# A change to a kernel

A Trainium2 kernel in Tile. Each change is traced through the code before it is run; then its result is given, and at the end why.

## The inputs

From the reference program:

~~~python
kernel_name = 'mk_gnn_preln_d4_gnn_r16_9c8155'
~~~

The reference program's inputs, by name, type and shape:

~~~text
x: float32 [3125, 64]
src: int32 [100000]
dst: int32 [100000]
edge_attr_64: float32 [100000, 64]
L0_gnn_W: float32 [8, 64, 64]
L0_gnn_a: float32 [8, 128, 1]
L0_gnn_merge_kernel: float32 [512, 64]
L1_gnn_w1_l: float32 [64, 64]
L1_gnn_b1: float32 [64]
L1_gnn_w1_r: float32 [64, 64]
L1_gnn_w2_l: float32 [64, 64]
L1_gnn_b2: float32 [64]
L1_gnn_w2_r: float32 [64, 64]
L2_gnn_W: float32 [64, 128]
L2_gnn_b: float32 [64]
L3_gnn_W_att: float32 [64, 512]
L3_gnn_att_src: float32 [8, 64]
L3_gnn_att_dst: float32 [8, 64]
L3_gnn_bias_att: float32 [64]
L3_gnn_W1: float32 [64, 128]
L3_gnn_b1: float32 [128]
L3_gnn_W2: float32 [128, 64]
L3_gnn_b2: float32 [64]
L3_gnn_ln1_g: float32 [64]
L3_gnn_ln1_b: float32 [64]
L3_gnn_ln2_g: float32 [64]
L3_gnn_ln2_b: float32 [64]
~~~

## The kernel

This version passes the check below. Parts that the changes do not touch are left out, as marked.

~~~python
from contextlib import ExitStack, contextmanager
import concourse.bass as bass
import concourse.tile as tile
from concourse import mybir
F32 = mybir.dt.float32
BF = mybir.dt.bfloat16
F8 = mybir.dt.float8e4
I16 = mybir.dt.int16
I32 = mybir.dt.int32
AF = mybir.ActivationFunctionType
ALU = mybir.AluOpType
AX = mybir.AxisListType
PSUM = bass.MemoryType.PSUM
DRAM = bass.MemoryType.DRAM
N, E, D, H = 3125, 100000, 64, 8
P = 128
# ... lines 17 to 28 left out
class Nodes:
# ... lines 30 to 32 left out
    def scope(self, bufs=2):
        with self.tc.tile_pool(name="n_work", reuse_waits="tile", bufs=1) as self.work, \
                self.tc.tile_pool(name="n_psum", reuse_waits="tile", bufs=bufs, space=PSUM) as self.psum:
# ... lines 36 to 132 left out
    def ln(self, out, X, relu=False, g=None, b=None, work=None):
        nc = self.nc
        n = X.shape[1]
        work = work or self.work
# ... lines 137 to 139 left out
        nc.vector.tensor_tensor(out, X, s[:, :, None].to_broadcast([P, n, D]), ALU.subtract)
# ... lines 141 to 155 left out
        for b0 in range(0, NB, 4):
# ... lines 157 to 165 left out
        for b0 in range(0, blocks, step):
# ... lines 167 to 220 left out
class General:
    def __init__(self, tc, nodes, ins, out, ctx):
        self.tc, self.nc, self.nd, self.ins, self.out = tc, tc.nc, nodes, ins, out
        nc = self.nc
        self.pool = ctx.enter_context(tc.tile_pool(name="g_pool", reuse_waits="tile", bufs=1))
        self.work = ctx.enter_context(tc.tile_pool(name="g_work", reuse_waits="tile", bufs=2))
        self.dr = ctx.enter_context(tc.tile_pool(name="g_dram", bufs=1, space=DRAM))
        self.psum = ctx.enter_context(tc.tile_pool(name="g_psum", reuse_waits="tile", bufs=1, space=PSUM))
# ... lines 229 to 233 left out
    def ids(self, key, t, f32=False):
        nc = self.nc
        k = self.work.tile([P, TJ], I32, name="g_i" + key)
        nc.sync.dma_start(k, self.ins[key][:, bass.ds(t, TJ)])
# ... lines 238 to 247 left out
    def aggregate(self, tab, gkey, okey, att, width, done):
        nc, tc, work = self.nc, self.tc, self.work
        nc.gpsimd.iota(self.iob, pattern=[[1, P]], base=0, channel_multiplier=0,
                       allow_small_or_imprecise_dtypes=True)
        with tc.For_i(0, NP, P) as b:
# ... lines 253 to 255 left out
            with tc.For_i(0, NT, TJ) as t:
# ... lines 257 to 261 left out
                elif att == "edge":
                    at = work.tile([P, TJ, D], F32, name="g_ae")
                    nc.sync.dma_start(at.rearrange("p (c j) f -> p c (j f)", j=K),
                                      self.ins["e"][bass.ds(t * P, CE), :].rearrange("(c p j) f -> p c (j f)", p=P, j=K))
# ... lines 266 to 291 left out
            done(b, acc)
            nc.vector.tensor_scalar(self.iob, self.iob, float(P), None, ALU.add)
    def attention(self, tab, sub):
        nc, work = self.nc, self.work
        k = 3 if sub else 2
        with self.tc.For_i(0, NT, TJ) as t:
# ... lines 298 to 307 left out
            if sub:
                nc.vector.tensor_tensor(z, z, gd[:, :, 2 * H:], ALU.subtract)
# ... lines 310 to 320 left out
    def maxima(self, init, out):
        nc, work = self.nc, self.work
# ... lines 323 to 325 left out
        with self.tc.For_i(0, NP, P) as b:
            nc.sync.dma_start(m, init[bass.ds(b, P), :])
            with self.tc.For_i(0, P, 1) as t:
                db = work.tile([P, NT], I32, name="g_db")
                nc.sync.dma_start(db, self.ins["dst"][bass.ds(t, 1), :].to_broadcast([P, NT]))
# ... lines 331 to 343 left out
    def run(self):
        nc, nd, dr, pool, work = self.nc, self.nd, self.dr, self.pool, self.work
# ... lines 346 to 353 left out
        nc.sync.dma_start(X, rows(self.ins["x"]))
# ... lines 355 to 421 left out
        nc.vector.tensor_tensor(self_a, self_a, m, ALU.subtract)
# ... lines 423 to 462 left out
class Fast:
    def __init__(self, tc, nodes, ins, out, pool, dbg=None):
        self.tc, self.nc, self.nd, self.ins, self.out, self.pool = tc, tc.nc, nodes, ins, out, pool
# ... lines 466 to 491 left out
    def first_edge(self, work, dn, nb):
# ... lines 493 to 504 left out
        for i in range(nb):
            g = work.tile([P, P], I32, name="fe_g", bufs=2)
            self.gather(g, self.ins["dnat"], ki[:, i:i + 1])
# ... lines 508 to 514 left out
    def setup(self, work, psum):
        nc, pool = self.nc, self.pool
        frow_i = work.tile([P, NT + 1], I32, name="frow_i")[:, :NT]
        nc.sync.dma_start(frow_i, self.ins["dfirst"].to_broadcast([P, NT]))
        sd = work.tile([P, NT + 8, 2], I32, name="sd")
        nc.scalar.dma_start(sd[:, :NT, :], self.ins["sd"][:EP].rearrange("(p j) o -> p j o", p=P))
        nc.scalar.dma_start(sd[:, NT:, :], self.ins["sd"][EP:].rearrange("(p j) o -> p j o", p=P))
# ... lines 522 to 548 left out
        nc.vector.tensor_tensor(dif, rr[:, 1:WIN + 1], rr[:, :WIN], ALU.subtract)
# ... lines 550 to 552 left out
        d1 = self.ins["sd"]
# ... lines 554 to 557 left out
    def late_setup(self, work, pool):
        nc = self.nc
        fr = work.tile([P, NT], I32, name="frow_i2")
        nc.sync.dma_start(fr, self.ins["dfirst"].to_broadcast([P, NT]))
# ... lines 562 to 570 left out
        nc.vector.tensor_tensor(base, dn, base, ALU.subtract)
# ... lines 572 to 577 left out
        nc.vector.scalar_tensor_tensor(self.left, self.row2, float(P // LW), r, ALU.mult, ALU.subtract)
        bad = work.tile([P, NT], F32, name="fe_s")
        di = work.tile([P, NT], I32, name="di")
        nc.sync.dma_start(di, self.ins["dst"])
# ... lines 582 to 585 left out
        nc.vector.tensor_tensor(self.drel, self.drel, bad, ALU.subtract)
# ... lines 587 to 589 left out
        nc.sync.dma_start(d3, self.ins["dst3"])
# ... lines 591 to 593 left out
        nc.vector.tensor_tensor(l0, bad, self.frow, ALU.subtract)
        dx = work.tile([P, NT], I32, name="frow_i2")
        nc.sync.dma_start(dx, self.ins["dnext3"])
# ... lines 597 to 604 left out
        nc.sync.dma_start(dc, self.ins["dnat"].rearrange("(a q) e -> q a e", q=112))
# ... lines 606 to 608 left out
        nc.vector.tensor_tensor(rp[:, :, 0, :], df, df[:, :, 0:1].to_broadcast([112, 7, P]), ALU.subtract)
# ... lines 610 to 621 left out
        for key, D1 in (("scjp", self.srcD), ("snat", self.src3D)):
            dc2 = work.tile([112, 7, P], I32, name="dc")
            nc.sync.dma_start(dc2, self.ins[key].rearrange("(a q) p -> q a p", q=112))
# ... lines 625 to 628 left out
        nc.sync.dma_start(self.sidx, self.ins["src"])
        self.sidx3 = pool.tile([P, NT], I32, name="sidx3")
        nc.sync.dma_start(self.sidx3, self.ins["src3"])
# ... lines 632 to 640 left out
        nc, work = self.nc, self.cw
# ... lines 642 to 678 left out
    def clip_lists(self, asd, pool, work, psum):
# ... lines 680 to 693 left out
        nc.vector.tensor_tensor(v, v, q, ALU.subtract)
# ... lines 695 to 782 left out
    def clip_sums(self, h, work, psum, total):
# ... lines 784 to 825 left out
        def d_sub(g):
            F = S[1, g]
            nc.gpsimd.tensor_tensor(F, R.pop((1, g)), F, ALU.subtract)
# ... lines 829 to 871 left out
        def parts():
# ... lines 873 to 875 left out
            for k in range(3):
                nc.vector.tensor_copy(self.cls[:, k, :], cs)
                if k < 2:
                    nc.vector.tensor_tensor(cs, cs, self.cls[:, k, :], ALU.subtract)
# ... lines 880 to 915 left out
    def layer0(self, X, h, ct):
        tc, nc, nd = self.tc, self.nc, self.nd
        with ExitStack() as ctx:
            small = ctx.enter_context(tc.tile_pool(name="l0_small", reuse_waits="tile", bufs=1))
# ... lines 920 to 928 left out
            psum = ctx.enter_context(tc.tile_pool(name="l0_psum", reuse_waits="tile", bufs=1, space=PSUM))
            self.cpsum = psum
            self.turn = False
            self.cw = ctx.enter_context(tc.tile_pool(name="c_work", reuse_waits="tile", bufs=1))
# ... lines 933 to 935 left out
            with nd.scope():
                nd.load_inputs()
                with tc.tile_pool(name="s_work", reuse_waits="tile", bufs=1) as sw:
# ... lines 939 to 966 left out
            acc = ctx.enter_context(tc.tile_pool(name="l0_acc", reuse_waits="tile", bufs=2, space=PSUM))
            work = ctx.enter_context(tc.tile_pool(name="l0_work", reuse_waits="tile", bufs=2))
# ... lines 969 to 1151 left out
            with tc.manual_schedule():
                for b in range(NB + 3):
                    if b < NB:
                        ed = eds.pop(b)
                        key = self.cw.tile([P, nw, WT], F32, name="key", bufs=2)
                        nc.vector.scalar_tensor_tensor(key, ed[:, :, :, 1], float(NB * P * b),
                                                       self.woff.to_broadcast([P, nw, WT]), ALU.subtract, ALU.subtract)
# ... lines 1159 to 1163 left out
                    for i in range(nw):
                        if b + 3 < NB:
                            self.count_fetch(b + 3, i, eds)
                        if b >= 3 and i % 4 == 0:
                            pieces = first_gain(i // 4, b - 3, W[i // 4])
                        if 0 <= b - 2 < NB:
                            if i % 4 == 0:
                                wgt = first_weigh(i // 4, b - 2, W)
                            if i % 2 == 0:
                                next(wgt)
                        def between():
                            if 0 <= b - 2 < NB and i == 0:
                                next(post[b - 2])
                            if 0 <= b - 1 < NB and i % 2:
                                next(post[b - 1])
                            if b >= 3:
                                next(pieces, None)
                        if b < NB:
                            pc = self.count_window(lo, key, i, between)
                            nc.scalar.copy(st[b][:, :, i * CW:(i + 1) * CW], pc.rearrange("p d h -> p h d"))
                        else:
                            between()
            f = self.flag()
            nc.vector.tensor_reduce(f, self.mult, axis=AX.X, op=ALU.max)
            nc.vector.tensor_scalar(f, f, 288.5, None, ALU.is_gt)
            CL = {}
            for u in range(2):
                evacuate(u)
            load_row(2)
            with tc.manual_schedule():
                when = self.clip_sums(h, work, psum, lambda: ACC[2][2][:, 440:441 + D])
                fin, todo = None, [2]
                W = {0: weigh(2, 0)}
                for n in range(2 * NB):
                    u, b = divmod(n + 2 * NB, NB)
                    if b == 3:
                        load_row(u + 1)
                    if n + 1 < 2 * NB:
                        W[n + 1] = weigh(*divmod(n + 1 + 2 * NB, NB))
                    gain(u, b, W.pop(n))
                    for f, a in when.get(n, ()):
                        f(*a)
                    if n == 32:
                        for k in range(2):
                            CL[k] = self.clip_head(k, work)
                    if n >= 33:
                        if fin is None and todo:
                            fin = finish(todo.pop(0), True)
                        if fin is not None and next(fin, self) is self:
                            fin = None
            todo += [3, 0, 1]
            CL[2] = self.clip_head(2, work)
            for u in range(4, 2 * H):
                hd, hf = divmod(u, 2)
                for b in range(NB):
                    gain(u, b, weigh(u, b))
                    if b == 3 and u + 1 < 2 * H:
                        load_row(u + 1)
                    if fin is None and todo:
                        fin = finish(todo.pop(0))
                    if fin is not None and (b % 2 or u < 5) and next(fin, self) is self:
                        fin = None
                if hf and hd + 1 < H:
                    CL[hd + 1] = self.clip_head(hd + 1, work)
                todo.append(u)
            C8 = [ct.tile([P, NB, P], F8, name=f"CT{b}") for b in range(NB)]
            for b in range(NB):
                nc.sync.dma_start(C8[b].rearrange("p h d -> p (h d)"), self.CD[b])
            O = work.tile([P, NB, D], F32, name="w", bufs=4)
            nc.vector.memset(O[D:, NB - 1, :], 0.0)
            close(0)
            for _ in finish(todo.pop()):
                pass
            close(1)
            nc.vector.scalar_tensor_tensor(X, O, 0.2, O, ALU.mult, ALU.max)
            return C8
    def thirds(self, work, xp, h, b0, b1):
        nc = self.nc
        hs, x = h[:, b0:b1, :], xp[:, b0:b1, :]
        r = work.tile([P, b1 - b0, D], F32, name="third_r")
        nc.scalar.copy(x[:, :, :D], hs)
        nc.vector.tensor_tensor(r, hs, x[:, :, :D], ALU.subtract)
        nc.scalar.copy(x[:, :, D:2 * D], r)
        nc.vector.tensor_tensor(r, r, x[:, :, D:2 * D], ALU.subtract)
        nc.scalar.copy(x[:, :, 2 * D:3 * D], r)
    def halves(self, work, xq, h, b0, b1):
        nc = self.nc
        hs, x = h[:, b0:b1, :], xq[:, b0:b1, :]
        r = work.tile([P, b1 - b0, D], F32, name="half_r")
        nc.scalar.copy(x[:, :, :D], hs)
        nc.vector.tensor_tensor(r, hs, x[:, :, :D], ALU.subtract)
        nc.scalar.activation(x[:, :, D:], r, AF.Copy, scale=2048.0)
    def layer1(self, X, h, C8, late):
        tc, nc, nd = self.tc, self.nc, self.nd
        with ExitStack() as ctx:
            pool = ctx.enter_context(tc.tile_pool(name="l1_pool", reuse_waits="tile", bufs=1))
            psum = ctx.enter_context(tc.tile_pool(name="l1_psum", reuse_waits="tile", bufs=2, space=PSUM))
            work = ctx.enter_context(tc.tile_pool(name="l1_work", reuse_waits="tile", bufs=2))
            x0 = pool.tile([P, NB, D], F32, name="x0")
            nc.sync.dma_start(x0, rows(self.ins["x"]))
            xp = [pool.tile([P, NB, 3 * D + 1], BF, name=f"xp{i}") for i in range(2)]
            for t in xp:
                nc.vector.memset(t[:, :, 3 * D:], 1.0)
            for b0 in range(0, NB, 5):
                Xs, hs = X[:, b0:b0 + 5, :], h[:, b0:b0 + 5, :]
                nc.vector.tensor_tensor(Xs, Xs, x0[:, b0:b0 + 5, :], ALU.add)
                nd.ln(hs, Xs, relu=True, work=work)
                self.thirds(work, xp[0], h, b0, b0 + 5)
            if "x1" in self.dbg:
                nc.sync.dma_start(rows(self.dbg["x1"]), X)
            def settle(b0, m, p, last):
                pv, bs = p[:, :m, :], slice(b0, b0 + m)
                if not last:
                    nc.vector.tensor_copy(self.deg[:, bs], pv[:, :, 3 * D])
                    nc.vector.tensor_scalar(self.rdeg[:, bs], pv[:, :, 3 * D], 1.0, None, ALU.max)
                    nc.vector.reciprocal(self.rdeg[:, bs], self.rdeg[:, bs])
                t = work.tile([P, 2, D], F32, name="l1t")[:, :m, :]
                nc.scalar.copy(t, pv[:, :, 2 * D:3 * D])
                nc.vector.tensor_tensor(t, t, pv[:, :, D:2 * D], ALU.add)
                nc.vector.tensor_tensor(t, t, pv[:, :, :D], ALU.add)
                A = work.tile([P, 2, P], F32, name="l1A")
                nc.vector.tensor_tensor(A[:, :m, :D], t, self.rdeg[:, bs, None].to_broadcast([P, m, D]), ALU.mult)
                nc.gpsimd.tensor_copy(A[:, :m, D:], h[:, bs, :])
                pt = psum.tile([P, 2, P], F32, name="l1pt")
                for i in range(m):
                    nc.tensor.transpose(pt[:, i, :], A[:, i, :], nd.ident)
                AT = work.tile([P, 2, P], F32, name="l1AT")
                nc.scalar.copy(AT[:, :m, :], pt[:, :m, :])
                po = psum.tile([P, 2, D], F32, name="l1po")
                for i in range(m):
                    nc.tensor.matmul(po[:, i, :], AT[:, i, :], nd.S2 if last else nd.S1, start=True, stop=True)
                hs, Xs = h[:, bs, :], X[:, bs, :]
                if not last:
                    nc.vector.tensor_tensor(hs, po[:, :m, :], nd.row("g1b1", m), ALU.add)
                    nc.scalar.activation(hs, hs, AF.Relu)
                    self.thirds(work, xp[1], h, b0, b0 + m)
                    return
                nc.vector.tensor_tensor(Xs, Xs, po[:, :m, :], ALU.add)
                nc.vector.tensor_tensor(Xs, Xs, nd.row("g1b2", m), ALU.add)
                nd.ln(hs, Xs, relu=True, work=work)
                nc.sync.dma_start(rows(self.T2)[:, bs, :], hs)
                self.halves(work, self.xq, h, b0, b0 + m)
            for last in range(2):
                todo = None
                for b0 in range(0, NB, 2):
                    m = min(2, NB - b0)
                    if b0 == 8 and not last:
                        with tc.tile_pool(name="ls_work", reuse_waits="tile", bufs=1) as lw:
                            self.late_setup(lw, late)
                    p = psum.tile([P, 2, 256], F32, name="l1p")
                    for b in range(b0, b0 + m):
                        for hi in range(NB):
                            nc.tensor.matmul(p[:, b - b0, :3 * D + 1], C8[b][:, hi, :], xp[last][:, hi, :],
                                             start=hi == 0, stop=hi == NB - 1)
                    if todo is not None:
                        settle(*todo)
                    todo = (b0, m, p, last)
                settle(*todo)
    def picker(self, pool):
        nc, nd = self.nc, self.nd
        self.RU = pool.tile([P, H + D], F32, name="RU")
        nc.vector.tensor_copy(self.RU[:D, :H], nd.U3[:, :H])
        nc.vector.tensor_copy(self.RU[:D, H:], nd.ident[:D, :D])
        nc.sync.dma_start(self.RU[D:], self.RU[:D])
        nc.vector.tensor_scalar(self.RU[D:], self.RU[D:], 1.0 / 2048.0, None, ALU.mult)
        self.sblk = self.iota(pool, [P, NB], F32, "sblk", [[P, NB]], mult=1)
    def pick(self, put, table, g, xq, RM, work, psum):
        nc = self.nc
        sr = work.tile([P, 16 * P], I16, name="pk_s", bufs=2)
        nc.sync.dma_start(sr, table[:, g * 16 * P:(g + 1) * 16 * P].to_broadcast([P, 16 * P]))
        pg = psum.tile([P, 4, 512], F32, name="pk_g")
        for b in range(NB):
            so = work.tile([P, 16 * P], F16, name="pk_o", bufs=3)
            nc.vector.tensor_scalar(so, sr, self.sblk[:, b:b + 1], None, ALU.is_equal)
            for i in range(4):
                nc.tensor.matmul(pg[:, i, :], xq[:, b, :], so[:, i * 512:i * 512 + 512],
                                 start=b == 0, stop=b == NB - 1)
        gT = work.tile([P, 16, P], F32, name="pk_t", bufs=1)
        for i in range(4):
            nc.scalar.copy(gT[:, 4 * i:4 * i + 4, :].rearrange("p t e -> p (t e)"), pg[:, i, :])
        for t0 in range(0, 16, 4):
            px = psum.tile([P, 4, RM.shape[1]], F32, name="pk_x")
            for t in range(4):
                nc.tensor.matmul(px[:, t, :], gT[:, t0 + t, :], RM, start=True, stop=True)
            put(t0, px)
    def layer2(self, X, h):
        tc, nc, nd = self.tc, self.nc, self.nd
        G = 4 * K
        with ExitStack() as ctx:
            pool = ctx.enter_context(tc.tile_pool(name="l2_pool", reuse_waits="tile", bufs=1))
            work = ctx.enter_context(tc.tile_pool(name="l2_work", reuse_waits="tile", bufs=4))
            nw = ctx.enter_context(tc.tile_pool(name="l2_node", reuse_waits="tile", bufs=2))
            psum = ctx.enter_context(tc.tile_pool(name="l2_psum", reuse_waits="tile", bufs=1, space=PSUM))
            zb = pool.tile([P, 512], BF, name="zb")
            nc.vector.memset(zb, 0.0)
            acc = {}
            def pieces(n0, n1):
                n = max(n0, 0)
                n1 = min(n1, NP)
                while n < n1:
                    k, q = divmod(n, 512)
                    m = min(n1 - n, 512 - q)
                    if k not in acc:
                        acc[k] = psum.tile([D, 512], F32, name="l2acc", bufs=2)
                        nc.tensor.matmul(acc[k], zb[:, :D], zb, start=True, stop=False, skip_group_check=True)
                    yield acc[k], q, n - n0, m
                    n += m
            def add(msg, oh, n0):
                for a, q, o, m in pieces(n0, n0 + D):
                    nc.tensor.matmul(a[:, q:q + m], msg, oh[:, o:o + m], start=False, stop=False,
                                     skip_group_check=True)
            def transposed(b0, n, name):
                pt = psum.tile([D, 4, P], F32, name="l2n")
                for i in range(n):
                    nc.tensor.transpose(pt[:, i, :], h[:, b0 + i, :], nd.ident)
                hT = nw.tile([D, 4, P], F32, name=name)
                nc.scalar.copy(hT[:, :n, :], pt[:, :n, :])
                return hT
            def settle(b0, b1):
                n = b1 - b0
                bs = slice(b0, b1)
                hb = nw.tile([D, 4, P], F32, name="hb")
                hf = hb.rearrange("p b e -> p (b e)")
                for a, q, o, m in pieces(P * b0, P * b1):
                    nc.scalar.copy(hf[:, o:o + m], a[:, q:q + m])
                yield
                hT = transposed(b0, n, "hT2")
                yield
                po = psum.tile([P, 2, 4, D], F32, name="l2n")
                for i in range(n):
                    nc.tensor.matmul(po[:, 0, i, :], hT[:, i, :], nd.L2T[:D, :], start=True, stop=True)
                    nc.tensor.matmul(po[:, 1, i, :], hb[:, i, :], nd.L2lo, start=True, stop=True)
                t = nw.tile([P, 4, D], F32, name="l2t")[:, :n, :]
# ... lines 1397 to 1417 left out
            done = 0
            active = None
            for g in range(NT // G):
                gt = work.tile([P, G, D], F32, name="l2g")
                ev = work.tile([P, G // K, K * D], F32, name="l2e")
                nc.sync.dma_start(ev, self.ins["e"][g * G * P:(g + 1) * G * P, :]
# ... lines 1424 to 1441 left out
                while done < len(cuts) - 1 and (2 * cuts[done + 1] <= g or g == NT // G - 1):
                    for _ in active or ():
                        pass
                    active = settle(cuts[done], cuts[done + 1])
                    done += 1
            for _ in active:
                pass
    def layer3(self, X, h):
# ... lines 1450 to 1455 left out
        with ExitStack() as ctx:
            pool = ctx.enter_context(tc.tile_pool(name="l3_pool", reuse_waits="tile", bufs=1))
# ... lines 1458 to 1493 left out
            nc.vector.tensor_tensor(q[:, 3, :], self.deg, self.left, ALU.subtract)
# ... lines 1495 to 1499 left out
            L1, span = [], []
            idx = pool.tile([P, 2, NB], I32, name="idx3")
            for s, (b0, b1) in enumerate(zip(SECT, SECT[1:])):
# ... lines 1503 to 1507 left out
                span.append((g0, g1))
# ... lines 1509 to 1512 left out
            work = ctx.enter_context(tc.tile_pool(name="l3_work", reuse_waits="tile", bufs=2))
            psum = ctx.enter_context(tc.tile_pool(name="l3_psum", reuse_waits="tile", bufs=1, space=PSUM))
# ... lines 1515 to 1526 left out
            def attend(g):
# ... lines 1528 to 1572 left out
                nc.vector.tensor_tensor(wf, lr[:, 0, :], lr[:, 1, :], ALU.subtract)
# ... lines 1574 to 1591 left out
                for (g0, g1), t in zip(span, L1):
# ... lines 1593 to 1622 left out
                nc.vector.tensor_tensor(a, pw[:, :n, :], nd.row("b2", n), ALU.add)
                nc.vector.tensor_tensor(a, a, x1, ALU.add)
                yield
                nd.ln(x1, a, g="ln2_g", b="ln2_b", work=work)
                nc.vector.tensor_tensor(X[:, b0:b1, :], X[:, b0:b1, :], x1, ALU.add)
                nc.sync.dma_start(rows(self.out)[:, b0:b1, :], X[:, b0:b1, :])
            def collect(s):
                b0, b1 = SECT[s], SECT[s + 1]
                n = b1 - b0
                if s < len(SECT) - 2:
                    R = work.tile([P, 6, 2, ROW], F32, name="l3r", bufs=1)
                    R = [R[:, b] for b in range(n)]
                else:
                    R = [work.tile([P, 2, ROW], F32, name="l3g", bufs=6) for b in range(n)]
                for b in range(n):
                    for i in range(2):
                        self.gather(R[b][:, i, :], L1[s], idx[:, i, b0 + b:b0 + b + 1])
                yield
                rv = [r.rearrange("p i (k c) -> p i k c", c=RW) for r in R]
                m = work.tile([P, 3, 6, H], F32, name="m3")[:, :, :n]
                mm = work.tile([P, 6, H], F32, name="mm3")[:, :n]
                dn = work.tile([P, 3, 6, H], F32, name="dn3")[:, :, :n]
                with tc.issue_after(order[-1]) if order else ExitStack():
                    for b in range(n):
                        nc.vector.tensor_copy(m[:, :2, b, :], rv[b][:, :, :, D + 1])
                        nc.vector.tensor_copy(dn[:, :2, b, :], rv[b][:, :, :, D])
                nc.vector.tensor_tensor(m[:, 2], asd[:, b0:b1, :H], asd[:, b0:b1, H:], ALU.add)
                nc.vector.scalar_tensor_tensor(m, m, 0.2, m, ALU.mult, ALU.max)
                nc.vector.tensor_tensor(mm, m[:, 0], m[:, 1], ALU.max)
                nc.vector.tensor_tensor(mm, mm, m[:, 2], ALU.max)
                for i in range(3):
                    nc.vector.tensor_tensor(m[:, i], m[:, i], mm, ALU.subtract)
                nc.scalar.activation(m, m, AF.Exp)
                nc.vector.tensor_tensor(dn[:, :2], dn[:, :2], m[:, :2], ALU.mult)
                nc.vector.tensor_tensor(mm, dn[:, 0], dn[:, 1], ALU.add)
                nc.vector.tensor_tensor(mm, mm, m[:, 2], ALU.add)
                nc.vector.tensor_scalar(mm, mm, 1e-16, None, ALU.add)
                nc.vector.reciprocal(mm, mm)
                for i in range(3):
                    nc.vector.tensor_tensor(m[:, i], m[:, i], mm, ALU.mult)
                yield
                def product(b, av):
                    pt = bank("l3m").rearrange("p (i e) -> p i e", e=P)
                    ak = av[:, 0].rearrange("p (k hh) f -> p k (hh f)", hh=2)
                    for k in range(4):
                        nc.tensor.transpose(pt[:, k, :], ak[:, k, :], nd.ident)
                    aT = work.tile([P, 4, P], F32, name="aT3")
                    nc.scalar.copy(aT, pt)
                    po = bank("pk_x")[:, :D]
                    for k in range(4):
                        nc.tensor.matmul(po, aT[:, k, :], nd.WS3[:, k, :], start=k == 0, stop=k == 3)
                    nc.vector.scalar_tensor_tensor(ao[:, b, :], po, 1.0 / H, nd.rowv["bias_att"], ALU.mult, ALU.add)
                before = None
                for b in range(b0, b1):
                    av = work.tile([P, 3, H, D], F32, name="av3")
                    for i in range(2):
                        nc.vector.tensor_tensor(av[:, i], rv[b - b0][:, i, :, :D],
                                                m[:, i, b - b0, :, None].to_broadcast([P, H, D]), ALU.mult)
                    for k in range(H):
                        nc.scalar.activation(av[:, 2, k, :], h[:, b, :], AF.Copy, scale=m[:, 2, b - b0, k:k + 1])
                    for i in (1, 2):
                        done = nc.vector.tensor_tensor(av[:, 0], av[:, 0], av[:, i], ALU.add)
                    if before is not None:
                        product(*before)
                    before = b, av
                    yield
                order.append(done.ins)
                product(*before)
                yield
                w = n if n < 5 else 3
                for c in range(b0, b1, w):
                    yield from ffn(c, c + w)
            ahead, got, active, s = 3, 0, None, 0
            for g in range(NG + ahead):
                if g < NG:
                    fetch(g)
                if g == NG - 3:
                    tail.append(psum.tile([P, 4, 512], F32, name="pk_g"))
                if g >= ahead:
                    attend(g - ahead)
                    if active is not None:
                        if next(active, 0) == 0:
                            active = None
                    if s < len(span) - 1 and g - ahead > span[s][1]:
                        while active is not None and next(active, 0) != 0:
                            pass
                        active = collect(s)
                        next(active)
                        s += 1
            last = collect(s)
            next(last)
            while next(active, 0) != 0:
                pass
            for _ in last:
                pass
    def run(self):
        tc, nc, nd, pool = self.tc, self.nc, self.nd, self.pool
        self.l2pe = set(range(1, 49, 3))
        self.l3pe = set(range(0, 46, 3))
        self.dr = tc.tile_pool(name="f_dram", bufs=1, space=DRAM)
        with self.dr as self.dr:
            dr = self.dr
            self.CD = dr.tile([NB, P, NB * P], F8, name="CD")
            self.CTD = dr.tile([NP, NS], F8, name="CTD")
            self.asTD = dr.tile([2 * H, NP], F32, name="asTD")
            self.asdD = dr.tile([NP, 2 * H], F32, name="asdD")
            self.hD = dr.tile([NP, D], F32, name="hD")
            self.rpD = dr.tile([NT, 2, P], BF, name="rpD")
            self.selD = dr.tile([1, NT * LW], BF, name="selD")
            self.src3D = dr.tile([1, EP], I16, name="src3D")
            self.srcD = dr.tile([1, EP], I16, name="srcD")
            self.lkD = dr.tile([EP + 1024, 2], F32, name="lkD")
            X = pool.tile([P, NB, D], F32, name="X")
            h = pool.tile([P, NB, D], F32, name="h")
            self.deg = pool.tile([P, NB], F32, name="deg")
            self.rdeg = pool.tile([P, NB], F32, name="rdeg")
            self.woff = self.iota(pool, [P, P // CW, 1], F32, "woff", [[CW * NB, P // CW], [0, 1]])
            nc.sync.dma_start(X, rows(self.ins["x"]))
            nd.basics()
            self.consts()
            def show(k):
                if k in self.dbg:
                    nc.sync.dma_start(rows(self.dbg[k]), X)
            counts = ExitStack()
            C8 = self.layer0(X, h, counts.enter_context(tc.tile_pool(name="ct_pool", reuse_waits="tile", bufs=1, side="right")))
            with tc.tile_pool(name="late", reuse_waits="tile", bufs=1) as late:
                self.T2 = dr.tile([NP, D], F32, name="T2")
                self.T3 = dr.tile([NP, H + D + 1], F32, name="T3")
                self.xq = late.tile([P, NB, 2 * D], F16, name="xq")
                self.layer1(X, h, C8, late)
                counts.close()
                show("x2")
                self.picker(late)
                self.asd3 = late.tile([P, NB, 2 * H], F32, name="asd3")
                self.xq3 = late.tile([P, NB, 2 * D], F16, name="xq3")
                self.layer2(X, h)
                show("x3")
                self.layer3(X, h)
def build(tc, ins, out, dbg=None):
    nc = tc.nc
    with tc.tile_pool(name="n_pool", reuse_waits="tile", bufs=1) as pool:
        nd = Nodes(tc, ins, pool)
        fired = pool.tile([1, 1], I32, name="fired")
        with tc.tile_pool(name="f_pool", reuse_waits="tile", bufs=1) as fp:
            fast = Fast(tc, nd, ins, out, fp, dbg)
            fast.run()
            with tc.tile_pool(name="fl_psum", reuse_waits="tile", bufs=1, space=PSUM) as ps:
                fm = fp.tile([P, 2], F32, name="fm")
                nc.vector.memset(fm, 1.0)
                nc.vector.tensor_reduce(fm[:, 0:1], fast.flags, axis=AX.X, op=ALU.max)
                p = ps.tile([1, 1], F32, name="flp")
                nc.tensor.matmul(p, fm[:, 0:1], fm[:, 1:2], start=True, stop=True)
                nc.vector.tensor_copy(fired, p)
            if dbg and "flags" in dbg:
                nc.sync.dma_start(dbg["flags"], fast.flags)
        if dbg is not None and "nogen" in dbg:
            return
        rv = nc.values_load(fired[0:1, 0:1], min_val=0, max_val=128 * 64,
                            skip_runtime_bounds_check_because="a sum of flags that are 0 or 1")
        with tc.If(rv > 0):
            with ExitStack() as ctx:
                ctx.enter_context(nd.scope())
                General(tc, nd, ins, out, ctx).run()
_NAMES = {'L0_gnn_W': 'W', 'L0_gnn_a': 'a', 'L0_gnn_merge_kernel': 'merge_kernel', 'L1_gnn_w1_l': 'w1_l',
          'L1_gnn_b1': 'g1b1', 'L1_gnn_w1_r': 'w1_r', 'L1_gnn_w2_l': 'w2_l', 'L1_gnn_b2': 'g1b2',
          'L1_gnn_w2_r': 'w2_r', 'L2_gnn_W': 'L2W', 'L2_gnn_b': 'L2b', 'L3_gnn_W_att': 'W_att',
          'L3_gnn_att_src': 'att_src', 'L3_gnn_att_dst': 'att_dst', 'L3_gnn_bias_att': 'bias_att',
# ... lines 1790 to 1811 left out
def kernel(**inputs):
# ... lines 1813 to 1817 left out
    ins = {k: nc.dram_tensor("in_" + k, v.shape, mybir.dt.from_np(v.dtype), kind="ExternalInput").ap()
           for k, v in arrays.items()}
    out = nc.dram_tensor("out_dram", (NP, D), F32, kind="ExternalOutput").ap()
    with tile.TileContext(nc, schedule_with_timeline_sim=True) as tc:
        build(tc, ins, out)
    r = _run(nc, [{"in_" + k: v for k, v in arrays.items()}], core_ids=[0])
    return r.results[0]["out_dram"][:N]
~~~

## The check

Each version is built for the chip and then run in the instruction-level simulator with its race detector on. The run must end, and the outputs must be finite and agree with the reference within bounds. A version can fail by a data race, a semaphore race, a deadlock, NaN or inf, wrong values, a read of memory that it has not written, or a refusal by the build. The simulator fills memory that was never written with NaN and refuses most reads of bytes that still belong to an earlier tile. Tile gives a tile its slot at its first write; tiles of one tag take their slots in the order in which the code first writes them, while other ready work may be reordered; a deadlock over slots is found when the kernel is built.

## Change 1, to the kernel above

~~~diff
--- before.py
+++ after.py
@@ -1703,7 +1703,7 @@
                     if active is not None:
                         if next(active, 0) == 0:
                             active = None
-                    if s < len(span) - 1 and g - ahead > span[s][1]:
+                    if s < len(span) - 1 and g - ahead > span[s][1] + (-3 if s == 3 else 0):
                         while active is not None and next(active, 0) != 0:
                             pass
                         active = collect(s)
~~~

### Trace

1. One hunk, in the driver loop of `layer3`. The gate for starting a section changes from `g - ahead > span[s][1]` to `g - ahead > span[s][1] + (-3 if s == 3 else 0)`. Only section 3 moves. It touches the DRAM tile `L1[3]`, the section buffer `R` (tags `l3r` or `l3g`), and `collect(3)`'s small tiles. Shapes and indices stay as they are.

2. Is `s == 3` reached inside the loop? `R` holds at most 6 blocks, the last section's list uses `bufs=6`, and `m` and `dn` are `[P, 3, 6, H]` tiles, so n is at most 6. N = 3125 needs 25 blocks of 128. Four sections cover at most 24, so at least five exist and `s < len(span) - 1` admits s = 3. The changed gate is live.

3. What does the old gate order? In one trip `attend(g - ahead)` comes first, then the gate. With `ahead` = 3 and g1 = `span[3][1]`, the old gate opens at g - ahead = g1 + 1. Groups 0 to g1 + 1 are then in the program. The new gate opens at g - ahead = g1 - 2, unless section 2 delays it, so groups g1 - 1 and g1 are not yet issued.

4. Does section 2 delay it? Section 2 opens at `span[2][1]` + 1. A group has 16*128 = 2048 edges, and 100000 edges over 3125 nodes is 32 per node, so a block is 4096 edges, about 2 groups. A section of three or more blocks spans at least 6 groups, so section 3's new threshold lies after section 2's start. The exact `SECT` is left out.

5. Middle trip with plausible numbers: a section ending at block 22 ends near edge 90112, which is group boundary 44. If g1 = 44, the old start follows `attend(45)` and the new start follows `attend(42)`. Edges 88064 to 90111 sit in group 43, which is not issued. If g1 is exclusive, one group is missing instead of two. The lines computing `span` are left out, so the amount of margin in g1 is unknown.

6. Who writes what `collect(3)` reads? It issues `self.gather(R[b][:, i, :], L1[s], idx[:, i, b0 + b:b0 + b + 1])` as soon as `next(active)` runs, for all blocks and both i. The loop `for (g0, g1), t in zip(span, L1):` ties each L1 tile to a group range; its writes are in left-out lines. Rows coming from groups after g1 - 2 would be written later in program order.

7. Would the dependency tracking repair that? It derives read-after-write from earlier writes. A write traced after the gather becomes a later writer that waits for the reader. That gives an ordered execution with old bytes, so neither a race nor a cycle follows. The Trainium skill's DMA page says a reader of DMA-written bytes has to wait on that writer's completion; here there is no prior writer to wait on.

8. Does the earlier start break buffer reuse? `l3r` has bufs=1. Before `active = collect(s)`, the loop `while active is not None and next(active, 0) != 0` drains the previous section, so all its readers of `R` precede the new gathers. `order[-1]` exists because section 2 has run to its end. No slot cycle arises. The `pk_g` tail allocation at g == NG - 3 is independent of the gate; whether section 3's FFN uses `tail` is in left-out lines.

9. What bytes come back? `L1[3]` is written for its own section. A row whose group has not run holds the NaN fill, unless a hidden line initialises the whole tile. The row feeds `m[:, :2, b, :]` from column D + 1 and `dn` from column D; these go through max, subtract, Exp and reciprocal, and the first D columns are multiplied into `av`. A NaN spreads to `ao` and on to `self.out`. If the table were pre-zeroed, the result would be finite but wrong.

10. The last section: `last = collect(s)` still follows every attend, and s still reaches len(span) - 1, earlier than before. Nothing new there.

11. Weighing: buffer reuse closes. The open point is the gather of rows owned by groups g1 - 1 and g1. It fails on every schedule unless the hidden span carries over a group of margin. The forecast is that late nodes of section 3 are gathered before their rows exist, showing first as NaN.

Verdict before the run: it produces NaN or inf (chance of passing: 25 in 100).

### Result

The version produced NaN or inf.

~~~text
NonfiniteError: l1d3_22518 has 528 nan elements, 0.78125% of the runs that the gather moves
~~~

## Trying a fix

Step 6 found it: the gather from `L1[3]` precedes a write it needs. The message's name `l1d3` likely is `L1[3]`, and 0.78125% is 1/128: one partition's row, whose 528 elements are NaN. The repair must trace that write first: -3 becomes -1, so group g1 precedes the start.

~~~diff
--- before.py
+++ after.py
@@ -1704,5 +1704,5 @@
                         if next(active, 0) == 0:
                             active = None
-                    if s < len(span) - 1 and g - ahead > span[s][1] + (-3 if s == 3 else 0):
+                    if s < len(span) - 1 and g - ahead > span[s][1] + (-1 if s == 3 else 0):
                         while active is not None and next(active, 0) != 0:
                             pass
~~~

The gate now opens once `attend` has run for group g1, still one group ahead of the original. Groups g1 - 1 and g1 then precede the gathers, whether g1 is inclusive or exclusive. No tile or slot count changes, and section 2 is still drained first. The remaining risk lies in left-out lines: `attend` may defer its row stores to a later call, or `span` may understate the last group. A pass is likely. Chance of passing: 82 in 100.

The patched version passed the check.

The pass confirms that gathers started after `attend` has run for group g1 find their rows written; the patched version was not run on a chip. The patch cures the fault by tracing the write first. It gives up two of the three groups of earlier start and keeps one. Whether an offset of -2 would also do is untested, and that -1 suffices could not be read from the printed lines, since those computing `span` are left out.

## Why change 1 failed

The deciding rule comes from the code: `attend` for every group that supplies `L1[s]` must be traced before `collect(s)`, which issues its gathers before its first `yield`. The lines that write `L1[s]` are left out; that they are reached through `attend` is inferred from `for (g0, g1), t in zip(span, L1):`, and the two runs, which differ only in the gate, agree with it. Before the change, `g - ahead > span[s][1]` protected these lines by letting groups through g1 + 1 be traced first. A chip would be harmed too (not run): the program itself places the gather before the write, so old DRAM bytes would enter the softmax.

The trace in hindsight. The forecast was right. Steps 3 and 6 decided it. The new gate also leaves group g1 + 1 unissued, which step 3's own count of the old gate shows; the patched version leaves it unissued as well and passes, so the missing row's write came with the `attend` call for group g1 - 1 or g1, and the runs do not say which. Step 7 correctly explained why no race appears. Steps 4 and 5 rested on left-out lines: the section sizes, `SECT` and how `span` is computed; block 22 and group 44 were examples. Step 9 left open whether the table was initialised elsewhere, and step 11 whether `span` held a margin. The NaN row settles the first, and shows that any margin was too small for the gate as changed. The NaN was caught at the gather, before the Exp and output path of step 9.

To carry over. When a gate that starts a consumer is moved earlier, list which producer calls are traced before it: Tile keeps the traced order of a read and a write of the same bytes, so a gather placed ahead of its DRAM writer reads old bytes without any race or deadlock.
